# A change to a kernel

A Trainium2 kernel in raw Bass. Each change is traced through the code before it is run; then its result is given, and at the end why.

## The inputs

The reference program's inputs, by name, type and shape:

~~~text
x: float32 [16, 128, 512]
ctx_2048: float32 [16, 128, 512]
L0_xattn_w: float32 [512]
L0_xattn_u: float32 [512]
L0_ffn_gate_w: float32 [8, 512]
L0_ffn_expert_gate_w: float32 [8, 256, 512]
L0_ffn_expert_up_w: float32 [8, 256, 512]
L0_ffn_expert_down_w: float32 [8, 512, 256]
L0_ffn_shared_gate_w: float32 [1024, 512]
L0_ffn_shared_up_w: float32 [1024, 512]
L0_ffn_shared_down_w: float32 [512, 1024]
L0_ffn_shared_expert_gate_w: float32 [1, 512]
~~~

## The kernel

This version passes the check below. Parts that the changes do not touch are left out, as marked.

~~~python
from contextlib import ExitStack
import concourse.bass as bass
from concourse import mybir
F32, F16, I32, U32 = mybir.dt.float32, mybir.dt.float16, mybir.dt.int32, mybir.dt.uint32
ALU, ACT, AX = mybir.AluOpType, mybir.ActivationFunctionType, mybir.AxisListType
ds = bass.ds
P = 128
B, T, H = 16, 128, 512
E, IE, IS, TOPK = 8, 256, 1024, 2
HC = H // P
IC = IE // P
SU = IS // IE
NSLOT = (TOPK * B * T + E * (P - 1)) // P
GUW, DW = HC * 2 * IE, IC * H
UW = GUW + DW
LAG = 2
NX = LAG + 1
NB = 6
SPLIT0 = 1
XS = 1024.0
EPS = 1e-5
RN = E + 1
SHARED, ROUTER = E, E + 1
S_GU, S_D, TANH, KAPPA, YINV = range(5)
HI_LO = [(0, 0), (0, 1), (1, 0)]
WKV0 = E * UW
SH0 = WKV0 + 4 * 2 * H
N_EXP = SU * B
GATHERS = 4
PADS = B * T
LISTS = E * B
XW = H + E
TOP_STEPS, GATE_STEPS, NORM_STEPS, SCALE_STEPS = 5, 1, 4, 10
CONSTS, WKVC = 17, 6
LIST_STEPS, ZEROS, PROBS = 5, 5, 4
def wait_from(eng, sem, value):
    if not (isinstance(value, int) and value <= 0):
        eng.wait_ge(sem, value)
def span(ap, start, n):
    return ap[:, start:start + n] if isinstance(start, int) else ap[:, ds(start, n)]
def rows(dram, t):
    return dram[t * P:(t + 1) * P, :] if isinstance(t, int) else dram[ds(t * P, P), :]
def turns(eng, turn):
    for i in range(SPLIT0):
        turn(i)
    turn(SPLIT0, shared_split=True)
    turn(LAG, j=0, se=0)
    turn(LAG + 1, j=1, se=1, he=0)
    turn(LAG + 2, j=2, se=2, he=1, le=0)
    with eng.Fori(LAG + 3, LAG + E - 1) as i:
        turn(i, j=i - LAG, se=i - LAG, he=i - (LAG + 1), le=i - (LAG + 2))
    turn(LAG + E - 1, j=E - 1, he=E - 2, le=E - 3)
    turn(LAG + E, j=E, le=E - 2)
    with eng.Fori(LAG + E + 1, B - 2) as i:
        turn(i, j=i - LAG)
    turn(B - 2, j=B - 2 - LAG)
    turn(B - 1, j=B - 1 - LAG)
class Link:
    def __init__(self, eng, sem):
        self.eng, self.sem, self.n = eng, sem, 0
    def __call__(self, ins):
        self.n += 1
        ins.then_inc(self.sem, 1)
        self.eng.wait_ge(self.sem, self.n)
def build(nc, x, ctx_t, wu, wr, wgu, wd, out):
    ctx = ExitStack()
    with ctx:
        def sb(name, shape, dt=F32):
            return ctx.enter_context(nc.sbuf_tensor(name, shape, dt))
        def bank(name):
            return ctx.enter_context(nc.psum_tensor(name, [P, 512], F32))
        def sems(names):
            return [ctx.enter_context(nc.semaphore(n)) for n in names.split()]
        xn_dram = nc.dram_tensor("xn_rows", (B * T + P, XW), F32).ap()
        ids_dram = nc.dram_tensor("lists", ((LISTS + 1) * P, 1), I32).ap()
        ids_tiles = ids_dram.rearrange("(r p) a -> r (p a)", p=P)
        wall = sb("wall", [P, SH0 + SU * UW])
        wall16 = wall[:, :].bitcast(F16)
        xt = sb("xt", [P, NX * 2 * H], F16)
        xb, cb = sb("xb", [P, NB * XW]), sb("cb", [P, 2 * H])
        kb, yb, xnb = sb("kb", [P, H]), sb("yb", [P, H]), sb("xnb", [P, H])
        growth, decay = sb("growth", [P, HC * T]), sb("decay", [P, HC * T])
        th = [sb(f"th{i}", [P, IE]) for i in range(2)]
        hb = [sb(f"hb{i}", [P, IE]) for i in range(2)]
        hx = [sb(f"hx{i}", [P, 2 * IE], F16) for i in range(2)]
        junk = sb("junk", [P, GUW // 2], mybir.dt.bfloat16)
        ident, ones, tri = sb("ident", [P, P]), sb("ones", [P, P]), sb("tri", [P, P])
        wkvc, wu_sb = sb("wkvc", [P, 8, HC]), sb("wu_sb", [P, 2 * HC])
        wr_raw, wr_hl = sb("wr_raw", [P, HC * RN]), sb("wr_hl", [P, 2, HC * RN], F16)
        st6, mv, nrm = sb("st6", [P, 2, 6]), sb("mv", [P, 2, 2]), sb("nrm", [P, 2, 4])
        mhalf, warm = sb("mhalf", [P, 1]), sb("warm", [P, 1])
        ssq, ssqe = sb("ssq", [P, 2 * SU]), sb("ssqe", [P, 4])
        scw, scf, sci = sb("scw", [P, 2]), sb("scf", [P, 10]), sb("sci", [P, 9], I32)
        scl = sb("scl", [P, (E + 2) * 5])
        lgt, mx8, ix8 = sb("lgt", [P, RN]), sb("mx8", [P, 8]), sb("ix8", [P, 8], U32)
        sg = sb("sg", [P, 1])
        lga, mxa, chosen = sb("lga", [P, B * E]), sb("mxa", [P, B]), sb("chosen", [P, TOPK])
        gate = sb("gate", [P, B])
        ones2, mask, pos2 = sb("ones2", [P, TOPK, E]), sb("mask", [P, E]), sb("pos2", [P, TOPK, E])
        starts, counts, pos = sb("starts", [P, E]), sb("counts", [P, E]), sb("pos", [P, E])
        posf = sb("posf", [P, TOPK])
        posi, toki, listi = sb("posi", [P, TOPK], I32), sb("toki", [P, 1], I32), sb("listi", [P, 1], I32)
        eidi, idsi, wsl = sb("eidi", [P, NSLOT], I32), sb("idsi", [P, NSLOT], I32), sb("wsl", [P, NSLOT])
        iota8, iotaj, iotap = sb("iota8", [P, E]), sb("iotaj", [P, NSLOT]), sb("iotap", [P, 1])
        half_y = sb("half_y", [P, 1])
        def taken(n, at=[0]):
            at[0] += n
            return cb[:, at[0] - n:at[0]]
        r_d, r_sum, r_inv = taken(B * E), taken(B), taken(B)
        r_cnt, r_tiles, r_end, r_off = taken(E).bitcast(I32), taken(E), taken(E), taken(E)
        r_cmp, r_eid, r_row, r_one, r_of = taken(NSLOT * E), taken(NSLOT), taken(E), taken(E), taken(2)
        ids_back, ids_float = yb[0:NSLOT, 0:P].bitcast(I32), yb[0:NSLOT, P:2 * P]
        late = [(B - NB + k) % NB for k in range(NB)]
        xg = [xb[:, k * XW:(k + 1) * XW] for k in late[0:GATHERS]]
        ye = [xb[:, k * XW:k * XW + H] for k in late[GATHERS:]]
        xe = [kb[:, :].bitcast(F16), xnb[:, :].bitcast(F16)]
        KT, YT, XT, LG = bank("KT"), bank("YT"), bank("XT"), bank("LG")
        GU = [bank("GU0"), bank("GU1")]
        HT, DN = bank("HT"), bank("DN")
        small_ld, x_ld, c_ld, e_ld = sems("small_ld x_ld c_ld e_ld")
        sh_ld, sh_lo = sems("sh_ld0 sh_ld1 sh_ld2 sh_ld3"), sems("sh_lo0 sh_lo1 sh_lo2 sh_lo3")
        xn_st, out_st, added = sems("xn_st out_st added")
        consts, tables, tables_act = sems("consts tables tables_act")
        stat1, agg1, norm1, k_rdy, k_t, kp1, exps, v1, v2 = sems(
            "stat1 agg1 norm1 k_rdy k_t kp1 exps v1 v2")
        scans, nd, rcp, ymul, y_rdy, y_t, x1_rdy, stat2, agg2, norm2 = sems(
            "scans nd rcp ymul y_rdy y_t x1_rdy stat2 agg2 norm2")
        xn_rdy, xn_t, x_hi, x_lo, logits, lg_rdy, gate_tanh, top, gated = sems(
            "xn_rdy xn_t x_hi x_lo logits lg_rdy gate_tanh top gated")
        gu, tanh, a1, h_rdy, h_t, h_hi, h_lo, dn, dn_free = sems("gu tanh a1 h_rdy h_t h_hi h_lo dn dn_free")
        sq, sq_sum, sq_red, exponents, scale_step, w_hi, w_ws, w_lo = sems(
            "sq sq_sum sq_red exponents scale_step w_hi w_ws w_lo")
        token, masked, ranked, listed, scattered, probs_st, weighed, rt, rt_exp, rt_pos = sems(
            "token masked ranked listed scattered probs_st weighed rt rt_exp rt_pos")
        ids_zero, ids_zst, ids_ld, ids_f, ids_t, ids_rdy = sems("ids_zero ids_zst ids_ld ids_f ids_t ids_rdy")
        gather = sems("gather0 gather1 gather2 gather3")
        g_t, g_hi, g_lo, wr_lo, half_rdy, waited = sems("g_t g_hi g_lo wr_lo half_rdy waited")
        def wkv(t, r, n=1):
            if isinstance(t, int):
                return wall[:, WKV0 + ((t % 2) * 4 + r) * H:WKV0 + ((t % 2) * 4 + r + n) * H]
            return wall[:, ds((t % 2) * (4 * H) + (WKV0 + r * H), n * H)]
        def wkv_chunk(t, r, c):
            off = WKV0 + r * H + c * T
            if isinstance(t, int):
                return wall[:, (t % 2) * 4 * H + off:(t % 2) * 4 * H + off + T]
            return wall[:, ds((t % 2) * (4 * H) + off, T)]
        def part(buf, t):
            return buf[:, (t % 2) * H:(t % 2 + 1) * H] if isinstance(t, int) else buf[:, ds((t % 2) * H, H)]
        def xrow(t):
            return span(xb, (t % NB) * XW, H)
        def xt_row(t, lo):
            return span(xt, (t % NX) * (2 * H) + lo * H, H)
        def split(base, off, n):
            return wall16[:, 2 * base + off:2 * base + off + n] if isinstance(base, int) \
                else wall16[:, ds(base * 2 + off, n)]
        def gate_up(base, lo, c, n=1):
            return split(base, lo * GUW + c * 2 * IE, n * 2 * IE)
        def down(base, lo, c, n=1):
            return split(base, 2 * GUW + lo * DW + c * H, n * H)
        def scale(row, k):
            return span(scl, row * 5 + k, 1)
        def sh_base(s):
            return SH0 + s * UW
        def plain(eng):
            eng.sem_inc(waited, 1)
        block = ctx.enter_context(nc.Block())
        @block.sync
        def _(sp):
            def load_x(t):
                wait_from(sp, out_st, (t - (NB - 1)) * 16)
                plain(sp)
                wait_from(sp, x_ld, t * 16)
                plain(sp)
                sp.dma_start(xrow(t), rows(x, t)).then_inc(x_ld, 16)
            def load_ctx(t):
                wait_from(sp, y_rdy, t - 1)
                plain(sp)
                wait_from(sp, c_ld, t * 16)
                plain(sp)
                sp.dma_start(part(cb, t), rows(ctx_t, t)).then_inc(c_ld, 16)
            def store_xn(t):
                sp.wait_ge(xn_rdy, t + 1)
                plain(sp)
                sp.dma_start(rows(xn_dram, t)[:, 0:H], xnb[:]).then_inc(xn_st, 16)
            def store_sum(j):
                sp.wait_ge(dn_free, j + 1)
                plain(sp)
                wait_from(sp, out_st, j * 16)
                plain(sp)
                sp.dma_start(rows(out, j), xrow(j)).then_inc(out_st, 16)
            def load_expert(e):
                base = (e + 1) * UW
# ... lines 193 to 199 left out
                sp.dma_start(span(wall, base, GUW), src[0]).then_inc(e_ld, 16)
                sp.dma_start(span(wall, base + GUW, DW), src[1]).then_inc(e_ld, 16)
            sp.dma_start(wu_sb[:], wu).then_inc(small_ld, 16)
            sp.dma_start(wr_raw[:], wr).then_inc(small_ld, 16)
            load_x(0)
            load_ctx(0)
            sp.wait_ge(ids_zero, 2)
            sp.dma_start(ids_tiles[0:LISTS, :], xnb[:, 0:P].bitcast(I32)).then_inc(ids_zst, 16)
            sp.dma_start(ids_tiles[LISTS:LISTS + 1, :], xnb[0:1, 0:P].bitcast(I32)).then_inc(ids_zst, 16)
            sp.dma_start(xn_dram[PADS:PADS + P, 0:H], yb[:]).then_inc(ids_zst, 16)
            sp.dma_start(xn_dram[PADS:PADS + P, H:XW], yb[:, 0:E]).then_inc(ids_zst, 16)
            sp.dma_start(out[PADS:PADS + P, :], yb[:]).then_inc(ids_zst, 16)
            for s in range(SU):
                sp.dma_start(span(wall, (4 + s) * UW, GUW), wgu[E + s]).then_inc(sh_ld[s], 16)
                sp.dma_start(span(wall, (4 + s) * UW + GUW, DW), wd[E + s]).then_inc(sh_ld[s], 16)
                if s == 0:
                    load_x(1)
                    load_ctx(1)
                    load_x(2)
            load_expert(0)
            load_expert(1)
            def turn(i, j=None, se=None, he=None, le=None, shared_split=False):
                is_first, is_last = isinstance(i, int) and i == 0, isinstance(i, int) and i == B - 1
                if not is_first and not is_last:
                    load_ctx(i + 1)
                if se is not None and not (isinstance(se, int) and se < 2):
                    load_expert(se)
                if not is_first:
                    store_xn(i - 1)
                if j is not None and not (isinstance(j, int) and j == 0):
                    store_sum(j - 1)
                if not (isinstance(i, int) and (i == 0 or i >= B - 2)):
                    load_x(i + 2)
            turns(sp, turn)
            store_xn(B - 1)
            sp.wait_ge(y_rdy, B)
            load_expert(E - 1)
            store_sum(B - LAG - 1)
            sp.wait_ge(rt, PROBS)
            sp.dma_start(xn_dram[0:PADS, H:XW].rearrange("(t p) e -> p t e", p=P),
                         r_d.rearrange("p (t e) -> p t e", e=E)).then_inc(probs_st, 16)
            for j in range(B - LAG, B - 1):
                store_sum(j)
            store_sum(B - 1)
            sp.wait_ge(out_st, 16 * B)
            sp.wait_ge(added, 16 * NSLOT)
        @block.gpsimd
        def _(pool):
            link = Link(pool, consts)
            pool.memset(yb[:], 0.0).then_inc(ids_zero, 1)
            pool.iota(xnb[:, 0:P].bitcast(I32), [[1, P]], base=PADS, channel_multiplier=0).then_inc(ids_zero, 1)
            for buf in (ssq, ssqe, scf, sci):
                link(pool.memset(buf[:], 0))
            link(pool.memset(mhalf[:], -0.5))
            link(pool.memset(ones[:], 1.0))
            link(pool.memset(ident[:], 0.0))
            link(pool.affine_select(out=ident[:], in_=ident[:], compare_op=ALU.not_equal, fill=1.0,
                                    base=0, pattern=[[-1, P]], channel_multiplier=1))
            link(pool.affine_select(out=tri[:], in_=ones[:], compare_op=ALU.is_gt, fill=0.0,
                                    base=0, pattern=[[1, P]], channel_multiplier=-1))
            link(pool.iota(decay[:], [[0, HC], [1, T]], base=0, channel_multiplier=0,
                           allow_small_or_imprecise_dtypes=True))
            link(pool.iota(toki[:], [[0, 1]], base=0, channel_multiplier=1))
            for buf, pattern, channel in ((iota8, [[1, E]], 0), (iotaj, [[1, NSLOT]], 0), (iotap, [[0, 1]], 1),
                                          (starts, [[B * T, E]], 0), (counts, [[B * T, E]], 0)):
                link(pool.iota(buf[:], pattern, base=0, channel_multiplier=channel,
                               allow_small_or_imprecise_dtypes=True))
            link(pool.memset(warm[:], 0.0))
            assert link.n == CONSTS
            def norm(t, k, stats_rdy, steps, used):
                pool.wait_ge(stats_rdy, t + 1)
                wait_from(pool, used, t)
                plain(pool)
                nc.gpsimd.tensor_scalar(nrm[:, k, 0:1], mv[:, k, 1:2], EPS, None, ALU.add).then_inc(steps, 1)
                nc.gpsimd.tensor_scalar(nrm[:, k, 1:2], mv[:, k, 0:1], -1.0, None, ALU.mult).then_inc(steps, 1)
                pool.wait_ge(steps, t * NORM_STEPS + 2)
                nc.gpsimd.tensor_tensor(nrm[:, k, 2:3], nrm[:, k, 0:1], mhalf[:], ALU.pow).then_inc(steps, 1)
                pool.wait_ge(steps, t * NORM_STEPS + 3)
                nc.gpsimd.tensor_tensor(nrm[:, k, 3:4], nrm[:, k, 1:2], nrm[:, k, 2:3], ALU.mult).then_inc(steps, 1)
            def first_product(t):
                pool.wait_ge(c_ld, t * 16 + 16)
                pool.wait_ge(exps, t + 1)
                nc.gpsimd.tensor_tensor(wkv(t, 1), wkv(t, 0), part(cb, t), ALU.mult).then_inc(v1, 1)
            def second_product(t):
                nc.gpsimd.tensor_tensor(wkv(t, 3), wkv(t, 2), part(cb, t), ALU.mult).then_inc(v2, 1)
            def expert_lo(e, k):
                raw = (e + 1) * UW + k * (GUW // 2)
                hi, lo = (gate_up(e * UW, q, 0, HC) if k < 2 else down(e * UW, q, 0, IC) for q in range(2))
                if k == 0:
                    pool.wait_ge(w_ws, e * 3 + 3)
                if k < 2:
# ... lines 291 to 295 left out
            def scales(k, row):
                base = 0 if isinstance(k, int) and k == 0 else k * SCALE_STEPS + 1
                TS, n = nc.gpsimd.tensor_scalar, 0
                def step(ins, wait=True):
                    nonlocal n
                    n += 1
                    ins.then_inc(scale_step, 1)
                    if wait:
                        pool.wait_ge(scale_step, base + n)
                        plain(pool)
# ... lines 306 to 308 left out
                e_gu, e_d, h_gu, h_d, tmp = (scf[:, c:c + 1] for c in (0, 1, 2, 3, 9))
                step(TS(scf[:, 0:4], sci[:, 0:4], 1.0, None, ALU.mult))
                step(TS(scf[:, 4:6], scf[:, 2:4], -1.0, 205.0, ALU.mult, ALU.add), False)
                step(TS(field[TANH], h_gu, 38.0, None, ALU.add), False)
                step(TS(tmp, h_gu, 2.0, 83.0, ALU.mult, ALU.add), False)
                step(TS(field[YINV], e_gu, -84.0, None, ALU.add))
                step(nc.gpsimd.tensor_tensor(field[KAPPA], tmp, e_gu, ALU.subtract), False)
                step(nc.gpsimd.tensor_tensor(field[YINV], field[YINV], h_d, ALU.add))
                step(TS(field[YINV], field[YINV], 0.0, 254.0, ALU.max, ALU.min))
                step(TS(sci[:, 4:9], scf[:, 4:9], float(1 << 23), None, ALU.mult))
                step(pool.tensor_copy(span(scl, row * 5, 5).bitcast(I32), sci[:, 4:9]))
                assert n == SCALE_STEPS
            norm(0, 0, agg1, norm1, k_rdy)
            def scatter(t):
                if isinstance(t, int) and t == 0:
                    pool.wait_ge(ids_zst, ZEROS * 16)
                else:
                    pool.wait_ge(scattered, t * (TOPK * 16))
                    plain(pool)
                    pool.tensor_scalar(toki[:], toki[:], P, None, ALU.add).then_inc(token, 1)
                    pool.wait_ge(token, t)
                    plain(pool)
                pool.wait_ge(listed, t * LIST_STEPS + LIST_STEPS)
                plain(pool)
                for k in range(TOPK):
                    pool.indirect_dma_start(ids_dram, bass.IndirectOffsetOnAxis(ap=posi[:, k:k + 1], axis=0),
                                            toki[:], None).then_inc(scattered, 16)
            scales(0, ROUTER)
            nc.gpsimd.tensor_scalar(scale(ROUTER, YINV), scale(ROUTER, TANH), 2.0, None,
                                    ALU.mult).then_inc(scale_step, 1)
            def turn(i, j=None, se=None, he=None, le=None, shared_split=False):
                if not (isinstance(i, int) and i == B - 1):
                    norm(i + 1, 0, agg1, norm1, k_rdy)
                if not (isinstance(i, int) and i == 0):
                    norm(i - 1, 1, agg2, norm2, xn_rdy)
                first_product(i)
                second_product(i)
                if not (isinstance(i, int) and i < 4):
                    scatter(i - 4)
                if le is not None:
                    for k in range(3):
                        expert_lo(le, k)
                if se is not None:
                    scales(se + 2, se)
                if shared_split:
                    scales(1, SHARED)
            turns(pool, turn)
            norm(B - 1, 1, agg2, norm2, xn_rdy)
            for t in range(B - 4, B):
                scatter(t)
            scales(E + 1, E - 1)
            pool.wait_ge(scattered, TOPK * B * 16)
            pool.wait_ge(rt_pos, 2)
            pool.indirect_dma_start(ids_back, None, ids_tiles,
                                    bass.IndirectOffsetOnAxis(ap=listi[0:NSLOT, 0:1], axis=0)).then_inc(ids_ld, 16)
            pool.wait_ge(ids_rdy, 1)
            pool.wait_ge(xn_st, 16 * B)
            pool.wait_ge(probs_st, 16)
            pool.wait_ge(out_st, 16 * (B - 2))
            def gather_tile(j):
                r = j % GATHERS
                if j >= GATHERS:
                    pool.wait_ge(gather[r], j // GATHERS * 16)
                wait_from(pool, weighed, j - GATHERS + 1)
                pool.indirect_dma_start(xg[r], None, xn_dram, bass.IndirectOffsetOnAxis(ap=idsi[:, j:j + 1], axis=0)
                                        ).then_inc(gather[r], 16)
            def add_rows(j):
                pool.wait_ge(dn_free, j + (B + 1))
                wait_from(pool, added, j * 16)
                pool.indirect_dma_start(out, bass.IndirectOffsetOnAxis(ap=idsi[:, j:j + 1], axis=0), ye[j % 2], None,
                                        compute_op=ALU.add).then_inc(added, 16)
            for j in range(GATHERS + 1):
                gather_tile(j)
            pool.wait_ge(out_st, 16 * B)
            for j in range(GATHERS + 1, NSLOT):
                gather_tile(j)
                add_rows(j - (GATHERS + 1))
            for j in range(NSLOT - (GATHERS + 1), NSLOT):
                add_rows(j)
        @block.scalar
        def _(act):
            def square(src, junk, n, out1):
                nc.scalar.activation(junk, src, ACT.Square, accum_out=out1).then_inc(sq, 1)
            act.wait_ge(consts, CONSTS)
            nc.scalar.activation(warm[:], mhalf[:], ACT.Tanh).then_inc(tables_act, 1)
            act.wait_ge(tables, WKVC)
            nc.scalar.activation(wkvc[:, 6, :], wkvc[:, 5, :], ACT.Exp).then_inc(tables_act, 1)
            act.wait_ge(small_ld, 32)
            square(wr_raw[:], junk[:, 0:HC * RN], HC * RN, ssqe[:, 0:1])
            def first_norm(t):
                act.wait_ge(norm1, (t + 1) * NORM_STEPS)
                wait_from(act, k_t, t)
                plain(act)
                nc.scalar.activation(kb[:], xrow(t), ACT.Identity, bias=nrm[:, 0, 3:4],
                                     scale=nrm[:, 0, 2:3]).then_inc(k_rdy, 1)
            def second_norm(t):
                act.wait_ge(norm2, (t + 1) * NORM_STEPS)
                wait_from(act, xn_t, t)
                wait_from(act, xn_st, 16 * t)
                if isinstance(t, int) and t == 0:
                    act.wait_ge(ids_zst, ZEROS * 16)
                plain(act)
                nc.scalar.activation(xnb[:], xrow(t), ACT.Identity, bias=nrm[:, 1, 3:4],
                                     scale=nrm[:, 1, 2:3]).then_inc(xn_rdy, 1)
            def both_exps(t):
                act.wait_ge(kp1, t + 1)
                wait_from(act, ymul, t - 1)
                plain(act)
                for c in range(HC):
                    nc.scalar.activation(wkv_chunk(t, 2, c), wkv_chunk(t, 1, c), ACT.Exp, bias=wkvc[:, 4, c:c + 1])
                nc.scalar.activation(wkv(t, 0), wkv(t, 1), ACT.Exp).then_inc(exps, 1)
            def act_hi(t):
                act.wait_ge(xn_t, t + 1)
                if not isinstance(t, int) or t >= NX:
                    act.wait_ge(gu, (t - NX + 1) * SU)
                plain(act)
                nc.scalar.activation(xt_row(t, 0), XT[:], ACT.Copy, scale=XS).then_inc(x_hi, 1)
            def router_out(t):
                act.wait_ge(logits, t + 1)
                wait_from(act, top, t * TOP_STEPS)
                nc.scalar.activation(lgt[:], LG[:, 0:RN], ACT.Copy, scale=scale(ROUTER, YINV)).then_inc(lg_rdy, 1)
                act.wait_ge(lg_rdy, t + 1)
                wait_from(act, gated, t * GATE_STEPS)
                nc.scalar.activation(sg[:], lgt[:, E:E + 1], ACT.Tanh, scale=0.5).then_inc(gate_tanh, 1)
            def unit_tanh(n, par, row):
                act.wait_ge(gu, n + 1)
                wait_from(act, h_rdy, n - 1)
                plain(act)
                nc.scalar.activation(th[par][:], GU[par][:, 0:IE], ACT.Tanh, scale=scale(row, TANH)).then_inc(tanh, 1)
            def unit_hi(n, par):
                act.wait_ge(h_t, n + 1)
                wait_from(act, dn, n - 1)
                nc.scalar.activation(hx[par][:, 0:IE], HT[:, 0:IE], ACT.Copy).then_inc(h_hi, 1)
            def shared_square(s):
                act.wait_ge(sh_ld[s], 32)
                wait_from(act, sq_sum, 1)
                raw = (4 + s) * UW
                square(span(wall, raw, GUW), span(wall, sh_base(s), GUW), GUW, ssq[:, s:s + 1])
                square(span(wall, raw + GUW, DW), span(wall, sh_base(s) + GUW, DW), DW, ssq[:, SU + s:SU + s + 1])
            def shared_hi(s):
                raw = (4 + s) * UW
                act.wait_ge(scale_step, 2 * SCALE_STEPS + 1)
                nc.scalar.activation(gate_up(sh_base(s), 0, 0, HC), span(wall, raw, GUW), ACT.Copy,
                                     scale=scale(SHARED, S_GU)).then_inc(w_hi, 1)
                nc.scalar.activation(down(sh_base(s), 0, 0, IC), span(wall, raw + GUW, DW), ACT.Copy,
                                     scale=scale(SHARED, S_D)).then_inc(w_hi, 1)
            def expert_square(e, k):
                if k == 0:
                    act.wait_ge(e_ld, (e + 1) * 32)
                    plain(act)
                    act.wait_ge(sq_sum, e + 2)
                act.wait_ge(sq, e * 3 + (2 * SU + 1 + k))
                plain(act)
                n = GUW // 2
                square(span(wall, (e + 1) * UW + k * n, n), junk[:], n, ssqe[:, (0, 2, 1)[k]:(0, 2, 1)[k] + 1])
# ... lines 464 to 485 left out
                def square_(k):
                    if se is not None:
                        expert_square(se, k)
                def hi_part(k):
                    if he is not None:
                        expert_piece(he, k)
                def scaled(k):
                    if le is not None:
                        expert_piece(le, k)
# ... lines 495 to 534 left out
            def shared_tile(j, beside=lambda u: None):
                n = SU * j
                unit_hi(n - 1, 1)
                for u in range(SU):
                    unit_tanh(n + u, u % 2, SHARED)
                    beside(u)
                    if u < SU - 1:
                        unit_hi(n + u, u % 2)
# ... lines 543 to 553 left out
            def last_expert(u):
                if u == 1:
                    expert_piece(E - 1, 0)
                if u == 2:
                    expert_piece(E - 1, 1)
                    expert_piece(E - 1, 2)
# ... lines 560 to 564 left out
            def gathered_hi(j, r):
                act.wait_ge(g_t, j + 1)
                wait_from(act, gu, N_EXP + j - 1)
                nc.scalar.activation(xe[r][:, 0:H], XT[:], ACT.Copy, scale=XS).then_inc(g_hi, 1)
            def expert_unit(j, r, ahead=True):
                e = act.value_load(span(eidi[0:1, :], j, 1), min_val=0, max_val=E - 1)
                if ahead:
                    gathered_hi(j + 1, 1 - r)
                unit_hi(N_EXP + j - 1, (N_EXP + 1 + r) % 2)
                unit_tanh(N_EXP + j, (N_EXP + r) % 2, e)
            act.wait_ge(rt_pos, 2)
            gathered_hi(0, 0)
            expert_unit(0, 0)
            with act.Fori(0, (NSLOT - 3) // 2) as m:
                expert_unit(m * 2 + 1, 1)
                expert_unit(m * 2 + 2, 0)
            expert_unit(NSLOT - 2, 1)
            expert_unit(NSLOT - 1, 0, ahead=False)
            unit_hi(N_EXP + NSLOT - 1, 0)
        @block.tensor
        def _(pe):
            def transposes(dst, src, n, done):
                for c in range(n):
                    ins = nc.tensor.transpose(dst[:, c * P:(c + 1) * P], src[:, c * P:(c + 1) * P], ident[:])
                ins.then_inc(done, 1)
            def keys_t(t):
                pe.wait_ge(k_rdy, t + 1)
                wait_from(pe, kp1, t)
                transposes(KT, kb, HC, k_t)
            def y_back(t):
                pe.wait_ge(y_rdy, t + 1)
                wait_from(pe, x1_rdy, t)
                transposes(YT, yb, HC, y_t)
            def xn_t_(t):
                pe.wait_ge(xn_rdy, t + 1)
                wait_from(pe, x_lo, t)
                transposes(XT, xnb, HC, xn_t)
# ... lines 602 to 613 left out
            def sum_squares(k, squares, routed):
                pe.wait_ge(sq, squares)
                wait_from(pe, lg_rdy, routed)
                wait_from(pe, sq_red, k)
                if isinstance(k, int) and k == 1:
                    nc.tensor.matmul(LG[:, 0:2 * SU], ones[:], ssq[:], start=True, stop=True).then_inc(sq_sum, 1)
                    return
                nc.tensor.matmul(LG[:, 0:2], ones[:], ssqe[:, 0:2], start=True, stop=False)
                nc.tensor.matmul(LG[:, 0:2], ones[:], ssqe[:, 2:4], start=False, stop=True).then_inc(sq_sum, 1)
            def ranks(t):
                pe.wait_ge(masked, t * 2 + 2)
                pe.wait_ge(lg_rdy, t + 2 if not isinstance(t, int) else min(t + 2, B))
                nc.tensor.matmul(LG[:, 16:16 + E], tri[:], mask[:], start=True, stop=True)
                nc.tensor.matmul(LG[:, 16 + E:16 + 2 * E], ones[:], mask[:], start=True, stop=True).then_inc(ranked, 1)
            def products(par, lhs, base, first, last):
                for m in range(first, last):
                    c, (xp, wp) = m // 3, HI_LO[m % 3]
                    ins = nc.tensor.matmul(GU[par][:], lhs(xp, c), gate_up(base, wp, c), start=m == 0,
                                           stop=m == 3 * HC - 1)
                return ins
            def hidden_t(n, par):
                pe.wait_ge(h_rdy, n + 1)
                wait_from(pe, h_lo, n)
                transposes(HT, hb[par], IC, h_t)
            def down_products(n, par, base, start, stop, sums):
                pe.wait_ge(h_lo, n + 1)
                if start:
                    wait_from(pe, dn_free, sums)
                for m in range(3 * IC):
                    c, (hp, wp) = m // 3, HI_LO[m % 3]
                    ins = nc.tensor.matmul(DN[:], hx[par][:, hp * IE + c * P:hp * IE + (c + 1) * P],
                                           down(base, wp, c), start=start and m == 0, stop=stop and m == 3 * IC - 1)
                ins.then_inc(dn, 1)
# ... lines 647 to 657 left out
            def shared_down(j, u):
                return sh_base(u), u == 0, u == SU - 1, j
# ... lines 660 to 714 left out
            def last_steps(u):
                if u == 0:
                    pe.wait_ge(listed, (B - 1) * LIST_STEPS + 2)
                    sum_squares(1 + E, 2 * SU + 1 + 3 * E, B)
                if u == 2:
                    pe.wait_ge(ids_f, 1)
                    nc.tensor.transpose(KT[:, 0:NSLOT], ids_float, ident[0:NSLOT, 0:NSLOT]).then_inc(ids_t, 1)
            shared_units(B - LAG, last_of_mix)
            shared_units(B - LAG + 1, last_steps)
            def gathered_t(j, r):
                pe.wait_ge(gather[r], 16 * (j // GATHERS + 1) if isinstance(j, int)
                           else ((j - r) // GATHERS) * 16 + 16)
                wait_from(pe, g_lo, j)
                transposes(XT, xg[r], HC, g_t)
            def expert_of(j):
                return pe.value_load(span(eidi[0:1, :], j, 1), min_val=0, max_val=E - 1) * UW
            def expert_unit(j, r, ahead=True):
                base = expert_of(j)
# ... lines 733 to 742 left out
            for j in range(GATHERS):
                expert_unit(j, j)
            with pe.Fori(1, (NSLOT - GATHERS) // GATHERS + 1) as m:
                for r in range(GATHERS):
                    expert_unit(m * GATHERS + r, r)
            for j in range(NSLOT // GATHERS * GATHERS, NSLOT):
                expert_unit(j, j % GATHERS, ahead=j < NSLOT - 1)
            n = N_EXP + NSLOT
            down_products(n - 2, n % 2, expert_of(NSLOT - 2), True, True, B + NSLOT - 2)
            hidden_t(n - 1, (n - 1) % 2)
            down_products(n - 1, (n - 1) % 2, expert_of(NSLOT - 1), True, True, B + NSLOT - 1)
        @block.vector
        def _(dve):
            TT, STT = nc.vector.tensor_tensor, nc.vector.scalar_tensor_tensor
            def grid(ap):
                return ap.rearrange("p (c t) -> p c t", t=T)
            def keys(t):
                dve.wait_ge(k_t, t + 1)
                wait_from(dve, ymul, t - 1)
                TT(wkv(t, 1), KT[:], growth[:], ALU.subtract).then_inc(kp1, 1)
            def scan_e(t):
                dve.wait_ge(c_ld, t * 16 + 16)
                dve.wait_ge(v1, t + 1)
                nc.vector.tensor_tensor_scan(wkv(t, 0), decay[:], wkv(t, 0), 0.0, ALU.mult, ALU.add).then_inc(scans, 1)
            def scan_ev(t):
                nc.vector.tensor_tensor_scan(wkv(t, 1), decay[:], wkv(t, 1), 0.0, ALU.mult, ALU.add).then_inc(scans, 1)
            def add_now(t):
                dve.wait_ge(scans, t * 2 + 2)
                dve.wait_ge(v2, t + 1)
                now, before = grid(wkv(t, 2, 2))[:, :, 1:T], grid(wkv(t, 0, 2))[:, :, 0:T - 1]
                TT(now, now, before, ALU.add).then_inc(nd, 1)
            def reciprocals(t, first, n):
                if first == 0:
                    dve.wait_ge(nd, t + 1)
                for c in range(first, first + n):
                    a = wkv_chunk(t, 2, c)
                    nc.vector.reciprocal(a, a).then_inc(rcp, 1)
            def quotient(t):
                dve.wait_ge(rcp, t * HC + HC)
                wait_from(dve, y_t, t)
                if isinstance(t, int) and t == 0:
                    dve.wait_ge(ids_zst, ZEROS * 16)
                TT(yb[:], wkv(t, 3), wkv(t, 2), ALU.mult).then_inc(ymul, 1)
                dve.wait_ge(ymul, t + 1)
                nc.vector.tensor_scalar(grid(yb[:])[:, :, 0:1], grid(part(cb, t))[:, :, 0:1], 1.0, None,
                                        ALU.mult).then_inc(y_rdy, 1)
            def read_row(t, k, stat):
                plain(dve)
                nc.vector.bn_stats(st6[:, k, :], xrow(t)).then_inc(stat, 1)
            def mean_var(t, k, stat, agg, used):
                dve.wait_ge(stat, t + 1)
                wait_from(dve, used, t * NORM_STEPS)
                plain(dve)
                nc.vector.bn_aggr(mv[:, k, :], st6[:, k, :]).then_inc(agg, 1)
            def stats_and_residual(t1, t2):
# ... lines 798 to 800 left out
                if t2 is not None:
                    dve.wait_ge(y_t, t2 + 1)
                    TT(xrow(t2), YT[:], xrow(t2), ALU.add).then_inc(x1_rdy, 1)
                if t1 is not None:
                    mean_var(t1, 0, stat1, agg1, norm1)
# ... lines 806 to 809 left out
            def act_lo(t):
                dve.wait_ge(x_hi, t + 1)
                STT(xt_row(t, 1), XT[:], XS, xt_row(t, 0), ALU.mult, ALU.subtract).then_inc(x_lo, 1)
            def small_steps(t=None, l=None, k=None):
                TS, base = nc.vector.tensor_scalar, None if l is None else l * LIST_STEPS
                if t is not None:
                    dve.wait_ge(lg_rdy, t + 1)
                    plain(dve)
                    nc.vector.max(mx8[:], lgt[:, 0:E]).then_inc(top, 1)
                if k is not None:
                    if not isinstance(k, int) or k > 0:
                        dve.wait_ge(scale_step, k * SCALE_STEPS + 1)
                        plain(dve)
                    dve.wait_ge(sq_sum, k + 1)
                    plain(dve)
                    if isinstance(k, int) and k == 1:
                        ins = nc.vector.tensor_reduce(scw[:], LG[:, 0:2 * SU].rearrange("p (a s) -> p a s", s=SU),
                                                      AX.X, ALU.max)
                    else:
                        ins = nc.vector.tensor_copy(scw[:], LG[:, 0:2])
                    ins.then_inc(sq_red, 1)
                if l is not None:
                    dve.wait_ge(ranked, l + 1)
                    TT(pos[:], counts[:], LG[:, 16:16 + E], ALU.add).then_inc(listed, 1)
                if t is not None:
                    dve.wait_ge(top, t * TOP_STEPS + 1)
                    plain(dve)
                    nc.vector.max_index(ix8[:], mx8[:], lgt[:, 0:E]).then_inc(top, 1)
                if k is not None:
                    dve.wait_ge(sq_red, k + 1)
                    TS(sci[:, 0:2], scw[:].bitcast(I32), 23, None, ALU.logical_shift_right).then_inc(exponents, 1)
                if l is not None:
                    dve.wait_ge(listed, base + 1)
                    TT(counts[:], counts[:], LG[:, 16 + E:16 + 2 * E], ALU.add).then_inc(listed, 1)
                    TT(pos2[:], ones2[:], pos[:].unsqueeze(1).to_broadcast([P, TOPK, E]), ALU.mult).then_inc(listed, 1)
                if t is not None:
                    dve.wait_ge(gate_tanh, t + 1)
                    TS(span(gate, t, 1), sg[:], 1.0, half_y[:], ALU.add, ALU.mult).then_inc(gated, 1)
                if k is not None:
                    dve.wait_ge(exponents, k * 3 + 1)
                    TS(sci[:, 2:4], sci[:, 0:2], 1, None, ALU.add).then_inc(exponents, 1)
                if t is not None:
                    TS(span(lga, t * E, E), lgt[:, 0:E], 1.0, None, ALU.mult).then_inc(top, 1)
                    TS(span(mxa, t, 1), mx8[:, 0:1], 1.0, None, ALU.mult).then_inc(top, 1)
                if l is not None:
                    dve.wait_ge(listed, base + 3)
                    nc.vector.tensor_reduce(posf[:], pos2[:], AX.X, ALU.add).then_inc(listed, 1)
                if k is not None:
                    dve.wait_ge(exponents, k * 3 + 2)
                    TS(sci[:, 2:4], sci[:, 2:4], 1, None, ALU.logical_shift_right).then_inc(exponents, 1)
                if t is not None:
                    dve.wait_ge(top, t * TOP_STEPS + 2)
                    wait_from(dve, masked, t * 2)
                    TS(chosen[:], ix8[:, 0:TOPK], 1.0, None, ALU.mult).then_inc(top, 1)
                if l is not None:
                    dve.wait_ge(listed, base + 4)
                    wait_from(dve, scattered, l * (TOPK * 16))
                    TS(posi[:], posf[:], 1.0, None, ALU.mult).then_inc(listed, 1)
            def choices(t):
                dve.wait_ge(top, t * TOP_STEPS + TOP_STEPS)
                wait_from(dve, listed, t * LIST_STEPS)
                TT(ones2[:], iota8[:].unsqueeze(1).to_broadcast([P, TOPK, E]),
                   chosen[:].unsqueeze(2).to_broadcast([P, TOPK, E]), ALU.is_equal).then_inc(masked, 1)
                dve.wait_ge(masked, t * 2 + 1)
                TT(mask[:], ones2[:, 0, :], ones2[:, 1, :], ALU.add).then_inc(masked, 1)
            def shared_lo(s):
                raw, base = (4 + s) * UW, sh_base(s)
                dve.wait_ge(w_hi, 2 * s + 3)
                STT(gate_up(base, 1, 0, HC), span(wall, raw, GUW), scale(SHARED, S_GU), gate_up(base, 0, 0, HC),
                    ALU.mult, ALU.subtract)
                STT(down(base, 1, 0, IC), span(wall, raw + GUW, DW), scale(SHARED, S_D), down(base, 0, 0, IC),
                    ALU.mult, ALU.subtract).then_inc(sh_lo[s], 1)
# ... lines 882 to 891 left out
            def hidden(n, par, row):
                dve.wait_ge(tanh, n + 1)
                STT(th[par][:], th[par][:], 1.0, GU[par][:, 0:IE], ALU.add, ALU.mult).then_inc(a1, 1)
                dve.wait_ge(a1, n + 1)
                wait_from(dve, h_t, n - 1)
                STT(hb[par][:], th[par][:], scale(row, KAPPA), GU[par][:, IE:2 * IE], ALU.mult,
                    ALU.mult).then_inc(h_rdy, 1)
            def hidden_lo(n, par):
                dve.wait_ge(h_hi, n + 1)
                TT(hx[par][:, IE:2 * IE], HT[:, 0:IE], hx[par][:, 0:IE], ALU.subtract).then_inc(h_lo, 1)
            def accumulate(j):
                dve.wait_ge(gated, j * GATE_STEPS + GATE_STEPS)
                dve.wait_ge(dn, j * SU + SU)
                STT(xrow(j), DN[:], span(gate, j, 1), xrow(j), ALU.mult, ALU.add).then_inc(dn_free, 1)
            dve.wait_ge(consts, CONSTS)
            stats_and_residual(0, None)
            dve.wait_ge(small_ld, 32)
            link = Link(dve, tables)
            w, u = wu_sb[:, 0:HC], wu_sb[:, HC:2 * HC]
            k_ = [wkvc[:, r, :] for r in range(8)]
            link(nc.vector.tensor_scalar(k_[0], w, 0.0, None, ALU.max))
            link(nc.vector.tensor_scalar(k_[1], k_[0], -1.0, None, ALU.mult))
            link(TT(k_[2], u, k_[1], ALU.max))
            link(TT(k_[3], k_[1], k_[2], ALU.subtract))
            link(TT(k_[4], u, k_[0], ALU.add))
            link(nc.vector.tensor_scalar(k_[5], w, 0.0, None, ALU.min))
            assert link.n == WKVC
            dve.wait_ge(tables_act, 2)
            for c in range(HC):
# ... lines 921 to 975 left out
            def shared_tile(j, beside=lambda u: None):
                n = SU * j
                hidden_lo(n - 1, 1)
                for u in range(SU):
                    hidden(n + u, u % 2, SHARED)
                    if u == 1:
                        accumulate(j - 1)
                    beside(u)
                    if u < SU - 1:
                        hidden_lo(n + u, u % 2)
            def last_of_mix(u):
                if u == 0:
                    stats_and_residual(None, B - 1)
                    choices(B - 3)
                if u == 1:
                    small_steps(t=B - 2)
                    act_lo(B - 1)
                    small_steps(l=B - 3)
                    choices(B - 2)
                if u == 2:
                    small_steps(t=B - 1, l=B - 2)
                    choices(B - 1)
                if u == 3:
                    probabilities()
                    small_steps(l=B - 1)
            step = Link(dve, rt)
            def probabilities():
                r3 = r_d.rearrange("p (t e) -> p t e", e=E)
                dve.wait_ge(top, TOP_STEPS * B)
                step(TT(r3, lga[:, :].rearrange("p (t e) -> p t e", e=E),
                        mxa[:].unsqueeze(2).to_broadcast([P, B, E]), ALU.subtract))
                dve.wait_ge(rt_exp, 1)
                step(nc.vector.tensor_reduce(r_sum, r3, AX.X, ALU.add))
                step(nc.vector.reciprocal(r_inv, r_sum))
                step(TT(r3, r3, r_inv.unsqueeze(2).to_broadcast([P, B, E]), ALU.mult))
                assert step.n == PROBS
            def tiles_of_lists():
                TS = nc.vector.tensor_scalar
                dve.wait_ge(listed, LIST_STEPS * B)
                step(TT(r_one, counts[:], starts[:], ALU.subtract))
                step(TS(r_cnt, r_one, float(P - 1), None, ALU.add))
                step(TS(r_cnt, r_cnt, P.bit_length() - 1, None, ALU.logical_shift_right))
                step(nc.vector.tensor_copy(r_tiles, r_cnt))
                step(nc.vector.tensor_tensor_scan(r_end, ones[:, 0:E], r_tiles, 0.0, ALU.mult, ALU.add))
                step(TT(r_off, r_end, r_tiles, ALU.subtract))
                step(TS(r_one, r_end, iotap[:], None, ALU.is_le))
                step(nc.vector.tensor_reduce(r_of[:, 0:1], r_one, AX.X, ALU.add))
                step(TS(r_of[:, 0:1], r_of[:, 0:1], float(E - 1), None, ALU.min))
                step(TS(r_one, iota8[:], r_of[:, 0:1], None, ALU.is_equal))
                step(STT(r_row, iota8[:], float(B), r_off, ALU.mult, ALU.subtract))
                step(TT(r_row, r_row, r_one, ALU.mult))
                step(nc.vector.tensor_reduce(r_of[:, 1:2], r_row, AX.X, ALU.add))
                step(TS(listi[:], r_of[:, 1:2], iotap[:], float(LISTS), ALU.add, ALU.min))
                step(TT(r_cmp.rearrange("p (j e) -> p j e", e=E), iotaj[:].unsqueeze(2).to_broadcast([P, NSLOT, E]),
                        r_end.unsqueeze(1).to_broadcast([P, NSLOT, E]), ALU.is_ge))
                step(nc.vector.tensor_reduce(r_eid, r_cmp.rearrange("p (j e) -> p j e", e=E), AX.X, ALU.add))
                TS(eidi[:], r_eid, float(E - 1), None, ALU.min).then_inc(rt_pos, 2)
            shared_tile(B - LAG, last_of_mix)
            def route_ends(u):
                if u == 0:
                    small_steps(k=E + 1)
                    tiles_of_lists()
                if u == 1:
                    dve.wait_ge(ids_ld, 16)
                    nc.vector.tensor_copy(ids_float, ids_back).then_inc(ids_f, 1)
                if u == 2:
                    dve.wait_ge(ids_t, 1)
                    nc.vector.tensor_copy(idsi[:], KT[:, 0:NSLOT]).then_inc(ids_rdy, 1)
                if u == 3:
                    last_expert_lo(0)
            shared_tile(B - LAG + 1, route_ends)
            last_expert_lo(1)
            def gathered_lo(j, r):
                dve.wait_ge(g_hi, j + 1)
                STT(xe[r][:, H:2 * H], XT[:], XS, xe[r][:, 0:H], ALU.mult, ALU.subtract).then_inc(g_lo, 1)
            def expert_rows(j, r):
                e = dve.value_load(span(eidi[0:1, :], j, 1), min_val=0, max_val=E - 1)
                if isinstance(j, int) and j < 2:
                    dve.wait_ge(out_st, 16 * B)
                else:
                    dve.wait_ge(added, j * 16 - 16)
                dve.wait_ge(weighed, j + 1)
                dve.wait_ge(dn, j + (N_EXP + 1))
                nc.vector.tensor_scalar(ye[r], DN[:], scale(e, YINV), span(wsl, j, 1), ALU.mult,
                                        ALU.mult).then_inc(dn_free, 1)
            def expert_unit(j, q, ahead=True):
                r = q % 2
                e = dve.value_load(span(eidi[0:1, :], j, 1), min_val=0, max_val=E - 1)
                if ahead:
                    gathered_lo(j + 1, 1 - r)
                hidden_lo(N_EXP + j - 1, 1 - r)
                nc.vector.tensor_scalar(span(wsl, j, 1), span(xg[q], e + H, 1), 1.0, None,
                                            ALU.mult).then_inc(weighed, 1)
                if isinstance(j, int) and j == 1:
                    accumulate(B - 1)
                if not (isinstance(j, int) and j < 2):
                    expert_rows(j - 2, r)
                hidden(N_EXP + j, r, e)
            dve.wait_ge(rt_pos, 2)
            gathered_lo(0, 0)
            for j in range(GATHERS):
                expert_unit(j, j)
            with dve.Fori(1, (NSLOT - GATHERS) // GATHERS + 1) as m:
                for q in range(GATHERS):
                    expert_unit(m * GATHERS + q, q)
            for j in range(NSLOT // GATHERS * GATHERS, NSLOT):
                expert_unit(j, j % GATHERS, ahead=j < NSLOT - 1)
            expert_rows(NSLOT - 2, NSLOT % 2)
            hidden_lo(N_EXP + NSLOT - 1, 0)
            expert_rows(NSLOT - 1, (NSLOT - 1) % 2)
def kernel(**inputs):
    import numpy as np
    from concourse import bacc
    from concourse.bass_utils import run_bass_kernel_spmd
    def halves(gate, up):
        both = np.stack([gate.reshape(-1, IE, HC, P), up.reshape(-1, IE, HC, P)], axis=1)
        return both.transpose(0, 4, 3, 1, 2).reshape(-1, P, GUW)
    def downs(w):
        return w.reshape(-1, H, IC, P).transpose(0, 3, 2, 1).reshape(-1, P, DW)
    a = {n: np.asarray(v) for n, v in inputs.items()}
    ffn = {n[len("L0_ffn_"):]: v for n, v in a.items() if n.startswith("L0_ffn_")}
    wr = np.concatenate([ffn["gate_w"], ffn["shared_expert_gate_w"]], axis=0)
    arrays = {
        "x": a["x"].reshape(B * T, H),
        "ctx_t": a["ctx_2048"].reshape(B, T, HC, P).transpose(0, 3, 2, 1).reshape(B * P, HC * T),
        "wu": np.concatenate([a["L0_xattn_w"].reshape(HC, P).T, a["L0_xattn_u"].reshape(HC, P).T], axis=1),
# ... lines 1102 to 1109 left out
    aps = {n: nc.dram_tensor(n, v.shape, F32, kind="ExternalInput").ap() for n, v in arrays.items()}
    out = nc.dram_tensor("out", (B * T + P, H), F32, kind="ExternalOutput").ap()
# ... lines 1112 to 1115 left out
~~~

## The check

Each version is built for the chip and then run in the instruction-level simulator with its race detector on. The run must end, and the outputs must be finite and agree with the reference within bounds. A version can fail by a data race, a semaphore race, a deadlock, NaN or inf, wrong values, a read of memory that it has not written, or a refusal by the build. The simulator fills memory that was never written with NaN and refuses most reads of bytes that still belong to an earlier tile. The race detector takes semaphore waits and drains, with what follows from them, as order. Queue order serves between TensorE's matmuls and transposes, except in the row-tile case below; on another engine it does not order a compute instruction's write after an earlier compute instruction's read, whatever the distance. It also counts as data races, when nothing orders them, two engines on one PSUM bank and 32-partition quadrant, reads included; two matmuls from different row tiles of one tiling mode into one bank and quadrant; and two Pool instructions in which different Q7 cores both read or both write the same 16 partitions, the cores being counted from each operand's start partition. A wait on an engine's compute instruction covers its earlier compute instructions. Most reads of SBUF or PSUM bytes last written under another tensor's name are refused, padding included.

## Change 1, to the kernel above

~~~diff
--- before.py
+++ after.py
@@ -33,6 +33,7 @@
 TOP_STEPS, GATE_STEPS, NORM_STEPS, SCALE_STEPS = 5, 1, 4, 10
 CONSTS, WKVC = 17, 6
 LIST_STEPS, ZEROS, PROBS = 5, 5, 4
+WAIT_STEPS = 8
 def wait_from(eng, sem, value):
     if not (isinstance(value, int) and value <= 0):
         eng.wait_ge(sem, value)
@@ -101,6 +102,7 @@
         posf = sb("posf", [P, TOPK])
         posi, toki, listi = sb("posi", [P, TOPK], I32), sb("toki", [P, 1], I32), sb("listi", [P, 1], I32)
         eidi, idsi, wsl = sb("eidi", [P, NSLOT], I32), sb("idsi", [P, NSLOT], I32), sb("wsl", [P, NSLOT])
+        before_i = sb("before_i", [P, 2 * NSLOT], I32)
         iota8, iotaj, iotap = sb("iota8", [P, E]), sb("iotaj", [P, NSLOT]), sb("iotap", [P, 1])
         half_y = sb("half_y", [P, 1])
         def taken(n, at=[0]):
@@ -119,7 +121,8 @@
         HT, DN = bank("HT"), bank("DN")
         small_ld, x_ld, c_ld, e_ld = sems("small_ld x_ld c_ld e_ld")
         sh_ld, sh_lo = sems("sh_ld0 sh_ld1 sh_ld2 sh_ld3"), sems("sh_lo0 sh_lo1 sh_lo2 sh_lo3")
-        xn_st, out_st, added = sems("xn_st out_st added")
+        xn_st, out_st = sems("xn_st out_st")
+        added, waits_rdy = sems("added_even added_odd"), sems("waits_rdy")[0]
         consts, tables, tables_act = sems("consts tables tables_act")
         stat1, agg1, norm1, k_rdy, k_t, kp1, exps, v1, v2 = sems(
             "stat1 agg1 norm1 k_rdy k_t kp1 exps v1 v2")
@@ -242,7 +245,8 @@
                 store_sum(j)
             store_sum(B - 1)
             sp.wait_ge(out_st, 16 * B)
-            sp.wait_ge(added, 16 * NSLOT)
+            for r in range(2):
+                sp.wait_ge(added[r], 16 * ((NSLOT + 1 - r) // 2))
         @block.gpsimd
         def _(pool):
             link = Link(pool, consts)
@@ -374,9 +378,17 @@
                                         ).then_inc(gather[r], 16)
             def add_rows(j):
                 pool.wait_ge(dn_free, j + (B + 1))
-                wait_from(pool, added, j * 16)
+                if j == 1:
+                    pool.wait_ge(waits_rdy, WAIT_STEPS)
+                    pool.wait_ge(added[0], 16)
+                if j > 1:
+                    for r in range(2):
+                        earlier = pool.value_load(before_i[0:1, r * NSLOT + j:r * NSLOT + j + 1],
+                                                  min_val=16, max_val=16 * ((NSLOT + 1) // 2))
+                        pool.wait_ge(added[r], earlier)
+                        plain(pool)
                 pool.indirect_dma_start(out, bass.IndirectOffsetOnAxis(ap=idsi[:, j:j + 1], axis=0), ye[j % 2], None,
-                                        compute_op=ALU.add).then_inc(added, 16)
+                                        compute_op=ALU.add).then_inc(added[j % 2], 16)
             for j in range(GATHERS + 1):
                 gather_tile(j)
             pool.wait_ge(out_st, 16 * B)
@@ -1030,11 +1042,23 @@
                         r_end.unsqueeze(1).to_broadcast([P, NSLOT, E]), ALU.is_ge))
                 step(nc.vector.tensor_reduce(r_eid, r_cmp.rearrange("p (j e) -> p j e", e=E), AX.X, ALU.add))
                 TS(eidi[:], r_eid, float(E - 1), None, ALU.min).then_inc(rt_pos, 2)
+            def earlier_adds():
+                TS, wait_step = nc.vector.tensor_scalar, Link(dve, waits_rdy)
+                cmp = r_cmp.rearrange("p (j e) -> p j e", e=E)
+                wait_step(TT(cmp, cmp, r_end.unsqueeze(1).to_broadcast([P, NSLOT, E]), ALU.mult))
+                wait_step(nc.vector.tensor_reduce(r_eid, cmp, AX.X, ALU.max))
+                for r in range(2):
+                    halved = before_i[:, r * NSLOT:(r + 1) * NSLOT]
+                    wait_step(TS(halved, r_eid, 1.0 - r, None, ALU.add))
+                    wait_step(TS(halved, halved, 1, None, ALU.logical_shift_right))
+                    wait_step(TS(halved, halved, 16.0, 16.0, ALU.mult, ALU.max))
+                assert wait_step.n == WAIT_STEPS
             shared_tile(B - LAG, last_of_mix)
             def route_ends(u):
                 if u == 0:
                     small_steps(k=E + 1)
                     tiles_of_lists()
+                    earlier_adds()
                 if u == 1:
                     dve.wait_ge(ids_ld, 16)
                     nc.vector.tensor_copy(ids_float, ids_back).then_inc(ids_f, 1)
@@ -1052,8 +1076,10 @@
                 e = dve.value_load(span(eidi[0:1, :], j, 1), min_val=0, max_val=E - 1)
                 if isinstance(j, int) and j < 2:
                     dve.wait_ge(out_st, 16 * B)
+                elif isinstance(j, int):
+                    dve.wait_ge(added[r], 16 * (j // 2))
                 else:
-                    dve.wait_ge(added, j * 16 - 16)
+                    dve.wait_ge(added[r], (j - r) * 8)
                 dve.wait_ge(weighed, j + 1)
                 dve.wait_ge(dn, j + (N_EXP + 1))
                 nc.vector.tensor_scalar(ye[r], DN[:], scale(e, YINV), span(wsl, j, 1), ALU.mult,
~~~

### Trace

1. The diff, hunk by hunk.
 - `WAIT_STEPS = 8`, a constant.
 - `before_i`, int32 `[P, 2*NSLOT]`, is a new SBUF tensor.
 - `added` becomes two semaphores, for even and odd slots; `waits_rdy` is new.
 - SP's last wait asks for 20 and 19 completions, one per parity.
 - `add_rows(j)` waits on counts loaded from `before_i`, no longer on `j * 16`, and increments `added[j % 2]`.
 - `earlier_adds()` on Vector rewrites `r_cmp` and `r_eid` and fills `before_i`; `route_ends` calls it after `tiles_of_lists()`.
 - `expert_rows` waits on `added[r]` before it rewrites `ye[r]`.

2. Sizes. NSLOT = (4096 + 8*127)//128 = 5112//128 = 39. Even slots 0..38 are 20, odd slots 1..37 are 19. SP's `(NSLOT + 1 - r) // 2` gives 20 and 19, so the final wait matches.

3. Space.
 - UW = 3072 words and `wall` = 40960 words = 163840 bytes.
 - `xt` 6144, `xb` 12480, `cb` 4096, `kb`/`yb`/`xnb` 6144, `growth`/`decay` 4096.
 - `th`, `hb`, `hx` and `junk` 8192 together; the three square constants 1536. Running sum: 206528.
 - `wkvc`, `wu_sb`, `wr_raw`, `wr_hl` 448; the other small tensors about 2132. Sum: 209108.
 - `before_i` adds 312, giving 209420 against about 208 KiB. Rounding some sixty small tensors up to 32 bytes adds about 1 KiB and still fits.
 - Semaphores come to about 91 of the 256 on the core, of which some are reserved.

4. Is the arithmetic of `earlier_adds` right? `r_cmp` holds `j >= r_end[e]`. The product with `r_end` and the max over e give s, the first slot of slot j's expert. For r=0, (s+1)>>1 counts even slots below s; for r=1, s>>1 counts odd ones. Times 16, at least 16. Example s=5: 3 even (0,2,4) and 2 odd (1,3), correct. For s=0 at j=2 both waits are 16, met by adds 0 and 1. The largest s is 38, giving 304 at most, inside `max_val` 320. Since s <= j, no wait asks for an add not yet issued, so no deadlock comes from here.

5. Steps and operands: 2 + 3*2 = 8 equals `WAIT_STEPS`. The shift runs on int32 input and output, and the other steps convert through fp32 on small integers. All operands are SBUF on Vector, and each new name has its own tensor.

6. Does the reduce overwrite `r_eid` while `TS(eidi[:], r_eid, ...)` still reads it? That TS has no wait of its own. The following TT increments `waits_rdy` and is waited on before the reduce is issued. A wait on a compute instruction covers earlier compute instructions on that engine, so it is closed. `r_cmp` was last read by a reduce whose `rt` step was waited for. Closed.

7. Who writes `before_i` before Pool's `value_load`? At j=1 Pool executes `wait_ge(waits_rdy, WAIT_STEPS)`, and all loads happen at j>1. Closed. Vector's production needs nothing from Pool's adds.

8. Can two DMAs in flight share one `added[r]`? The Trainium skill on DMA engines warns that such a count can be met by mixed completions. Add j waits `dn_free >= j + 17`, that is, on `expert_rows(j)`, which waited on `added[r]`. For j=2 symbolic, (2-0)*8 = 16: add 0. For j=33, r=1: 32*8 = 256: 16 odd adds 1..31. For j=34 static: 16*17 = 272: adds 0..32. For j=38: 304: adds 0..36. So add j-2 has landed before add j is issued, and each semaphore has one DMA in flight. The same wait protects `ye[r]`. No semaphore race.

9. Which adds may now overlap? Adds j and j+1 of one expert. Each accumulates into `out` rows named by `idsi`. The skill's DMA page says that an accumulate reads and later writes its destination with nothing holding the bytes, and that neither queue nor engine orders two DMAs. Therefore the rows must be disjoint. For real tokens of one expert a token appears once in the list, so they are disjoint. Padding occurs only in an expert's last tile, and a different expert's tile waits on everything before its own first slot. Closed for real tiles.

10. What of slots past the last real tile? `listi` is `min(..., LISTS)`, so every such slot takes row `LISTS` of `ids_tiles`. That row was written by `sp.dma_start(ids_tiles[LISTS:LISTS + 1, :], xnb[0:1, 0:P]...)` with the iota `base=PADS`: ids 2048..2175. All trailing slots name the same 128 rows of `out`.

11. Are trailing slots ordered with each other? For them every `r_end <= j`, so s is the total tile count, the same for all. Take a total of 36, as when the eight remainders fill about half a tile each (32 + 4). Slots 36, 37 and 38 get even (37>>1)*16 = 288 and odd 18*16 = 288, which cover adds 0..35 only. Add 36 raises `added[0]` to 304. Add 37 waits for 288 on both, and through `expert_rows(37)` for (37//2)*16 = 288 on `added[1]`. Neither covers add 36.

12. Does another wait order add 37 after add 36? `dn_free >= 54` needs matmuls, `weighed` and `added[1]`; gather waits concern `gather[r]` and `weighed`. None follows from add 36's completion. Only add 38 follows add 36, through `ye[0]`. So adds 36/37 and 37/38 are unordered read-modify-writes of rows 2048..2175. The old `wait_from(pool, added, j * 16)` closed this.

13. When does the overlap vanish? Only with a total of 38 or 39, leaving one or no trailing slot; remainders adding up to at least six tiles' worth of padding are uncommon. The values stay zero, because `xn_dram` pad rows and their probabilities are zero, so outputs would remain right; the access is still a conflict on DRAM bytes. Could the detector skip indirect writes? The two scatters per tile in `scatter` are unordered but hit distinct positions, which fits tracking by actual rows and does not decide it.

14. Left-out lines (`expert_unit` on PE, `load_expert`, parts of `scales`) do not touch the printed adds. Pool's 74 unrolled `value_load` registers are short-lived; the printed code shows no bound on them.

15. Forecast: counts, parity waits and buffers hold. The fault to be met first is a data race in `out`'s pad rows between trailing all-pad adds, likely for ordinary routing. The doubt left is whether the routing leaves two trailing slots and whether the detector follows the indirect rows.

Verdict before the run: it fails with a data race (chance of passing: 36 in 100).

### Result

The version failed with a data race.

~~~text
RaceCondition: Single-core race (core 0)
READ(out) without proper synchronization with prior op WRITE(out) that updates added_odd to 304, but this READ only waited on added_odd >= 288. Both are SDMA packets (numbered per (queue, engine) ring, over the whole run, in the order their producers registered them): prior is packet #109 on SWDGE queue 0 (qPoolDynamic) engine 0; current is packet #110 on SWDGE queue 0 (qPoolDynamic) engine 0: same ring (engine 0), but no packet from #109 up to (not including) #110 carries DMB, and a bit on the later packet itself orders nothing before it. Remedy: DMB on the earlier packet (or one between them [cut]
Prior Instruction I-2430 :  PL DMACopy out=[dt.float32@out_set:[[512, 2176], [1, 512]]] in=[dt.float32@xb_set+1560:[[3120, 128], [1, 512]], dt.int32@idsi_set+37:[[39, 128], [1, 1]], R[Pool_last_index_2428]] queue=qPoolDynamic mode=Copy oob_is_err=True cce_op=AluOpType.add single_packet=False ant_dge_precooked=False  update:S[added_odd]+=16
Current Instruction I-2456 :  PL DMACopy out=[dt.float32@out_set:[[512, 2176], [1, 512]]] in=[dt.float32@xb_set+1040:[[3120, 128], [1, 512]], dt.int32@idsi_set+38:[[39, 128], [1, 1]], R[Pool_last_index_2454]] queue=qPoolDynamic mode=Copy oob_is_err=True cce_op=AluOpType.add single_packet=False ant_dge_precooked=False  update:S[added_even]+=16
~~~

## Trying a fix

Steps 11 and 12 found it. `idsi_set+37` raises `added_odd` to 304; `idsi_set+38` waits only for 288, so `s` is 36 or 37. Trailing slots need `s = j`, including the 36/37 pair, while adds of one expert may still overlap. The message's remedy is cut.

~~~diff
--- before.py
+++ after.py
@@ -34,5 +34,5 @@
 CONSTS, WKVC = 17, 6
 LIST_STEPS, ZEROS, PROBS = 5, 5, 4
-WAIT_STEPS = 8
+WAIT_STEPS = 9
 def wait_from(eng, sem, value):
     if not (isinstance(value, int) and value <= 0):
@@ -1046,5 +1046,7 @@
                 TS, wait_step = nc.vector.tensor_scalar, Link(dve, waits_rdy)
                 cmp = r_cmp.rearrange("p (j e) -> p j e", e=E)
-                wait_step(TT(cmp, cmp, r_end.unsqueeze(1).to_broadcast([P, NSLOT, E]), ALU.mult))
+                ends, past = cmp[:, :, 0:E - 1], cmp[:, :, E - 1:E]
+                wait_step(TT(ends, ends, r_end[:, 0:E - 1].unsqueeze(1).to_broadcast([P, NSLOT, E - 1]), ALU.mult))
+                wait_step(TT(past, past, iotaj[:].unsqueeze(2), ALU.mult))
                 wait_step(nc.vector.tensor_reduce(r_eid, cmp, AX.X, ALU.max))
                 for r in range(2):
~~~

The last column of `r_cmp` is 1 only past all real tiles, so multiplying it by `iotaj` makes `s = j` there. Slot 37 then waits for even 304 and odd 288, slot 38 for 304 on both; real slots keep their counts. The steps become 1 + 1 + 1 + 6 = 9, and no wait counts an add not yet issued. The small risk is the one-column view, or a later fault that this stop hid. Chance of passing: 90 in 100.

The patched version passed the check.

The pass confirms that adds 37 and 38 are now ordered and that no second fault was hidden behind them; the patched version was not run on a chip. It cures the fault. Real slots keep the change's computed counts, so adds of one expert may still overlap; only the overlap of trailing pad adds is given up. The run does not show that a 36/37 pair occurred. The printed code shows no other place to mend.

## Why change 1 failed

The rule that decides the case is on the Trainium skill's DMA page: an accumulate reads its destination and writes it later, and being on one ring does not order two of them: wait for the earlier DMA's completion. Before the change, `wait_from(pool, added, j * 16)` gave that order.

A chip could overlap the adds too. But the pad rows of `xn_dram`, their weights and the `out` pad rows start from the zeroed `yb`, so a lost addition loses zero: by the printed code only the checker objects (not run).

The trace in hindsight. The forecast before the run of change 1 was right. Steps 11 and 12 decided it. Step 11 takes a total of 36 as its example; a total of 37 fits the message, since no 36/37 pair was reported.

Step 10 is false: "every such slot takes row `LISTS`". `listi` is p + 112 minus the last expert's `r_off`, capped at 128, so a trailing slot takes an unused row of expert 7's list unless p minus that `r_off` reaches 16. The finding stands, because `ids_tiles[0:LISTS, :]` was filled with the same iota.

The result settles both doubts of step 15: at least two slots trail, and the checker follows these adds. Step 14 rested partly on left-out lines. Step 3 miscounts the small tensors: the code shows about forty, not sixty, which leaves the fit unchanged. The patched version adds no tensor, so that total still holds.

To carry over. When a full chain of waits between accumulating indirect DMAs is replaced by computed counts, check that any two adds that can name the same rows are still ordered, slots beyond the real work that share pad rows included.
